# Reordering the softmax-mask, scaling and layer-norm steps of the last graphs on the vector and GpSimd engines

A Trainium2 kernel in raw Bass, reviewed for correctness before it was run.

## The reference

~~~python
import numpy as np
import jax
import jax.numpy as jnp
def _softmax(x, axis=-1):
    return jax.nn.softmax(x, axis=axis)
def _gelu(x):
    return jax.nn.gelu(x, approximate=True)
def _silu(x):
    return jax.nn.silu(x)
def _sigmoid(x):
    return jax.nn.sigmoid(x)
def _layernorm(x, axis=-1, eps=1e-05):
    m = jnp.mean(x, axis=axis, keepdims=True)
    v = jnp.var(x, axis=axis, keepdims=True)
    return (x - m) / jnp.sqrt(v + eps)
def _scatter_add(tgt, idx, src, axis=0):
    return tgt.at[idx].add(src)
def _segment_sum(src, seg, n):
    return jax.ops.segment_sum(src, seg, n)
kernel_name = 'mk_adj_resnorm_d1_adj_r2_a13a8f'
def setup_inputs(seed: int=0):
    np.random.seed(seed)
    _w = jnp.asarray
    def _rec_inputs():
        import jax
        import jax.numpy as jnp
        _gk = jax.random.key(seed)
        x = -0.0001538 + 1 * jax.random.normal(jax.random.fold_in(_gk, 1), (128, 128, 384), jnp.float32)
        _a = jax.random.bernoulli(jax.random.fold_in(_gk, 2), 0.0625, (128, 128, 128))
        _a = jnp.logical_or(_a, jnp.swapaxes(_a, -1, -2))
        _a = jnp.logical_or(_a, jnp.eye(128, dtype=bool))
        _af = _a.astype(jnp.float32)
        _af = _af * jax.random.uniform(jax.random.fold_in(_gk, 3), (128, 128, 128), jnp.float32, 0.05, 4.42607)
        adj = _af
        return (x, adj)
    x, adj = _rec_inputs()
    def _L0_gnn_setup():
        import jax, jax.numpy as jnp
        import numpy as np
        NUM_HEADS = 12
        HIDDEN = 384
        HEAD = HIDDEN // NUM_HEADS
        SCALE = HIDDEN ** (-0.5)
        key = jax.random.key(seed)
        ks = jax.random.split(key, 8)
        B, N = (16, 256)
        std = HIDDEN ** (-0.5)
        return {'x': jax.random.normal(ks[0], (B, N, HIDDEN), dtype=jnp.float32), 'encoding_bias': jax.random.normal(ks[1], (B, N, N), dtype=jnp.float32), 'Wq': jax.random.normal(ks[2], (HIDDEN, HIDDEN), dtype=jnp.float32) * std, 'Wk': jax.random.normal(ks[3], (HIDDEN, HIDDEN), dtype=jnp.float32) * std, 'Wv': jax.random.normal(ks[4], (HIDDEN, HIDDEN), dtype=jnp.float32) * std, 'bv': jax.random.normal(ks[5], (HIDDEN,), dtype=jnp.float32) * 0.01, 'Wo': jax.random.normal(ks[6], (HIDDEN, HIDDEN), dtype=jnp.float32) * std, 'bo': jax.random.normal(ks[7], (HIDDEN,), dtype=jnp.float32) * 0.01}
    _L0_gnn_all = _L0_gnn_setup()
    _L0_gnn_in = {k: v for k, v in _L0_gnn_all.items() if k in ('Wq', 'Wk', 'Wv', 'bv', 'Wo', 'bo')}
    del _L0_gnn_all
    return {'x': x, 'adj': adj, 'L0_gnn_Wq': _L0_gnn_in['Wq'], 'L0_gnn_Wk': _L0_gnn_in['Wk'], 'L0_gnn_Wv': _L0_gnn_in['Wv'], 'L0_gnn_bv': _L0_gnn_in['bv'], 'L0_gnn_Wo': _L0_gnn_in['Wo'], 'L0_gnn_bo': _L0_gnn_in['bo']}
def reference(x, adj, L0_gnn_Wq, L0_gnn_Wk, L0_gnn_Wv, L0_gnn_bv, L0_gnn_Wo, L0_gnn_bo):
    import jax
    import jax.numpy as jnp
    def _L0_gnn_ref(x, encoding_bias, Wq, Wk, Wv, bv, Wo, bo):
        import jax, jax.numpy as jnp
        import numpy as np
        NUM_HEADS = 12
        HIDDEN = 384
        HEAD = HIDDEN // NUM_HEADS
        SCALE = HIDDEN ** (-0.5)
        B, N, _ = x.shape
        q = (x @ Wq.T).reshape(B, N, NUM_HEADS, HEAD)
        k = (x @ Wk.T).reshape(B, N, NUM_HEADS, HEAD)
        v = (x @ Wv.T + bv).reshape(B, N, NUM_HEADS, HEAD)
        a = jnp.einsum('bnhd,bmhd->bhnm', q, k) * SCALE + encoding_bias[:, None, :, :]
        pad_mask = jnp.all(a == 0, axis=-1)
        a = jnp.where(pad_mask[..., None], -jnp.inf, a)
        a = jax.nn.softmax(a, axis=-1)
        a = jnp.nan_to_num(a)
        o = jnp.einsum('bhnm,bmhd->bnhd', a, v).reshape(B, N, HIDDEN)
        return o @ Wo.T + bo
    x = _layernorm(x + _L0_gnn_ref(x, adj, L0_gnn_Wq, L0_gnn_Wk, L0_gnn_Wv, L0_gnn_bv, L0_gnn_Wo, L0_gnn_bo), axis=-1)
    return x
_drawn_inputs = setup_inputs
def setup_inputs(seed=0):
    import zlib
    import numpy as np
    out = dict(_drawn_inputs(seed))
    spreads = {}
    factors = {'L0_gnn_bv': 5.273, 'L0_gnn_bo': 5.82}
    for name, (base, spread) in spreads.items():
        noise = np.random.default_rng([zlib.crc32(name.encode()), seed]).standard_normal(out[name].shape)
        drawn = base * np.exp(spread * noise) if base else spread * noise
        out[name] = jnp.asarray(drawn.astype(out[name].dtype))
    for name, factor in factors.items():
        out[name] = (out[name] * factor).astype(out[name].dtype)
    return out
~~~

## The kernel before

This version passed the check below.

~~~python
import concourse.bass as bass
from concourse import mybir
from contextlib import ExitStack
BATCH, N, HIDDEN, HEADS = 128, 128, 384, 12
HEAD = HIDDEN // HEADS
P = 128
CHUNKS = HIDDEN // P
ROWS = P // HEAD
QUAD = 4
QUADS = BATCH // QUAD
TOK = QUAD * N
QK = 2 * CHUNKS
HALF = HEADS // 2
SCALE = float(HIDDEN) ** -0.5
EPS = 1e-5
WARM_UP = 30
BIG = 3.0e38
LN_STEPS = 3
W_PARTS = ([(slice(k * P, (k + 1) * P), SCALE) for k in range(CHUNKS)] +
           [(slice(i * HIDDEN, (i + 1) * HIDDEN), 1.0) for i in range(1, 4)])
MASK_STEPS = 6
PAIR = 2 * N
PAIR_QUADS = (QUADS - 1,)
LAST = QUADS - 1
TAIL = BATCH - 10
def pair_blocks(n):
    return 2 * (n % CHUNKS), 2 * (n % CHUNKS) + 1
def pair_tokens(n):
    return slice(PAIR * (n // CHUNKS), PAIR * (n // CHUNKS + 1))
def home(t):
    return 1 if t == BATCH - 1 else 0
def in_spare(t):
    return t <= TAIL and t % 2 == 0
def attention_kernel(nc, x, xT, adj, wq_t, wk_t, wv_t, wo_t, bv, bo, out):
    f32 = mybir.dt.float32
    f32r = mybir.dt.float32r
    ACT = mybir.ActivationFunctionType
    ALU = mybir.AluOpType
    AX = mybir.AxisListType
    ctx = ExitStack()
    with ctx:
        def sb(name, shape, dt=f32):
            return ctx.enter_context(nc.sbuf_tensor(name, shape, dt))
        def bank(name):
            return ctx.enter_context(nc.psum_tensor(name, [P, 512], f32))
        def sem(name):
            return ctx.enter_context(nc.semaphore(name))
        x_sb = [sb(f"x_sb{p}", [P, QUAD, HIDDEN]) for p in range(2)]
        adj_sb = [sb(f"adj_sb{p}", [P, QUAD, N]) for p in range(2)]
        xT_raw = sb("xT_raw", [P, CHUNKS, TOK])
        xT_hi = [sb(f"xT_hi{p}", [P, CHUNKS, TOK], f32r) for p in range(2)]
        xT_lo = [sb(f"xT_lo{p}", [P, CHUNKS, TOK], f32r) for p in range(2)]
        qkT = [sb(f"qkT{p}", [P, QK, TOK]) for p in range(2)]
        v_sb = [sb(f"v_sb{p}", [P, QUAD, HIDDEN]) for p in range(2)]
        neg_a = [sb(f"neg_a{p}", [P, HEADS, N]) for p in range(2)]
        neg_max = [sb(f"neg_max{p}", [P, HEADS]) for p in range(2)]
        row_sum = [sb(f"row_sum{p}", [P, HEADS]) for p in range(2)]
        probs = [sb(f"probs{p}", [P, HEADS, N]) for p in range(2)]
        fold = sb("fold", [P, HEADS, N // 2])
        neg_sum = sb("neg_sum", [P, HEADS])
        live = sb("live", [P, HEADS])
        inv_sum = sb("inv_sum", [P, HEADS])
        row_scale = sb("row_scale", [P, HEADS])
        pT = [sb(f"pT{p}", [P, HEADS, N]) for p in range(2)]
        oT_hi = sb("oT_hi", [P, CHUNKS, N], f32r)
        oT_lo = sb("oT_lo", [P, CHUNKS, N], f32r)
        y_sb = sb("y_sb", [P, HIDDEN])
        stats = sb("stats", [P, 6])
        mean_var = sb("mean_var", [P, 2])
        var_eps = sb("var_eps", [P, 1])
        minus_half = sb("minus_half", [P, 1])
        inv_std = sb("inv_std", [P, 1])
        out_sb = sb("out_sb", [P, QUAD, HIDDEN])
        w_raw = sb("w_raw", [P, CHUNKS, 4 * HIDDEN])
        w_hi = sb("w_hi", [P, CHUNKS, 4 * HIDDEN], f32r)
        w_lo = sb("w_lo", [P, CHUNKS, 4 * HIDDEN], f32r)
        bv_sb = sb("bv_sb", [P, HIDDEN])
        bo_sb = sb("bo_sb", [P, HIDDEN])
        ident = sb("ident", [P, P])
        score_bank = ctx.enter_context(nc.psum_tensor("score_bank", [P, ROWS, 512], f32))
        spare = score_bank[:, 0:CHUNKS, HIDDEN:512]
        pT_bank = [bank(f"pT_bank{i}") for i in range(2)]
        turn_bank = [bank(f"turn_bank{i}") for i in range(2)]
        w_loaded = [sem(f"w_loaded_{name}") for name in "qkvo"]
        b_loaded = sem("b_loaded")
        xT_loaded = sem("xT_loaded")
        x_loaded = [sem(f"x_loaded{p}") for p in range(2)]
        adj_loaded = [sem(f"adj_loaded{p}") for p in range(2)]
        out_stored = [sem(f"out_stored{b}") for b in range(QUAD)]
        ident_steps = sem("ident_steps")
        w_hi_done = sem("w_hi_done")
        w_lo_done = sem("w_lo_done")
        xT_hi_done = sem("xT_hi_done")
        xT_lo_done = sem("xT_lo_done")
        qk_psum = sem("qk_psum")
        qk_done = sem("qk_done")
        v_psum = sem("v_psum")
        v_done = sem("v_done")
        scores_psum = sem("scores_psum")
        neg_a_done = sem("neg_a_done")
        exp_done = sem("exp_done")
        fold_done = sem("fold_done")
        mask_steps = sem("mask_steps")
        scale_done = sem("scale_done")
        probs_done = sem("probs_done")
        pT_psum = sem("pT_psum")
        pT_done = sem("pT_done")
        oT_psum = sem("oT_psum")
        oT_hi_done = sem("oT_hi_done")
        oT_lo_done = sem("oT_lo_done")
        y_psum = sem("y_psum")
        y_read = sem("y_read")
        ln_steps = sem("ln_steps")
        inv_std_done = sem("inv_std_done")
        out_done = sem("out_done")
        xb_done = sem("xb_done")
        block = ctx.enter_context(nc.Block())
        @block.sync
        def _(sp):
            for b in range(QUAD):
                sp.sem_inc(out_stored[b], 16)
            def load_x(q):
                sp.dma_start(x_sb[q % 2][:, :, :], x[bass.ds(QUAD * q, QUAD), :, :]
                             .rearrange("b n f -> n b f")).then_inc(x_loaded[q % 2], 16)
            def load_adj(q):
                sp.dma_start(adj_sb[q % 2][:, :, :], adj[bass.ds(QUAD * q, QUAD), :, :]
                             .rearrange("b n m -> n b m")).then_inc(adj_loaded[q % 2], 16)
            def load_xT(q):
                sp.dma_start(xT_raw[:, :, :], xT[bass.ds(q, 1), :, :, :]
                             .rearrange("q p c t -> p (q c) t")).then_inc(xT_loaded, 16)
            load_xT(0)
            for i, w in enumerate((wq_t, wk_t, wv_t, wo_t)):
                sp.dma_start(w_raw[:, :, i * HIDDEN:(i + 1) * HIDDEN],
                             w.rearrange("(c p) o -> p c o", p=P)).then_inc(w_loaded[i], 16)
            for vec, tile in ((bv, bv_sb), (bo, bo_sb)):
                sp.dma_start(tile[:, :], vec.rearrange("(a f) -> a f", a=1).broadcast_to([P, HIDDEN]))\
                  .then_inc(b_loaded, 16)
            load_adj(0)
            load_adj(1)
            sp.wait_ge(xT_lo_done, CHUNKS)
            load_xT(1)
            load_x(0)
            load_x(1)
            sp.wait_ge(xT_lo_done, 2 * CHUNKS)
            load_xT(2)
            for q in range(QUADS):
                for b in range(QUAD):
                    if b == 2 and q + 3 < QUADS:
                        sp.wait_ge(xT_lo_done, CHUNKS * (q + 3))
                        load_xT(q + 3)
                    sp.wait_ge(out_done, QUAD * q + b + 1)
                    sp.dma_start(out[bass.ds(QUAD * q + b, 1), :, :].rearrange("b n f -> n (b f)"),
                                 out_sb[:, b, :]).then_inc(out_stored[b], 16)
                    if b == 1 and q + 2 < QUADS:
                        sp.wait_ge(neg_a_done, 16 * q + 16)
                        load_adj(q + 2)
                if q + 2 < QUADS:
                    load_x(q + 2)
            for b in range(QUAD):
                sp.wait_ge(out_stored[b], 16 * (QUADS + 1))
        @block.tensor
        def _(pe):
            def split_product(dst, stat_hi, stat_lo, mov_hi, mov_lo):
                for c in range(CHUNKS):
                    nc.tensor.matmul(dst, stat_hi(c), mov_hi(c), start=(c == 0), stop=False)
                    nc.tensor.matmul(dst, stat_hi(c), mov_lo(c), start=False, stop=False)
                    last = nc.tensor.matmul(dst, stat_lo(c), mov_hi(c), start=False, stop=(c == CHUNKS - 1))
                return last
            def project_qk(q, n, turn):
                p = q % 2
                if q not in PAIR_QUADS:
                    split_product(turn_bank[turn][:, :],
                                  lambda c: w_hi[:, c, n * P:(n + 1) * P], lambda c: w_lo[:, c, n * P:(n + 1) * P],
                                  lambda c: xT_hi[p][:, c, :], lambda c: xT_lo[p][:, c, :]).then_inc(qk_psum, 1)
                    return
                tok = pair_tokens(n)
                for i, k in enumerate(pair_blocks(n)):
                    last = split_product(turn_bank[turn][:, i * PAIR:(i + 1) * PAIR],
                                         lambda c: w_hi[:, c, k * P:(k + 1) * P],
                                         lambda c: w_lo[:, c, k * P:(k + 1) * P],
                                         lambda c: xT_hi[p][:, c, tok], lambda c: xT_lo[p][:, c, tok])
                last.then_inc(qk_psum, 1)
            def project_v(t, turn):
                p, tok = (t // QUAD) % 2, slice((t % QUAD) * N, (t % QUAD + 1) * N)
                split_product(turn_bank[turn][:, 0:HIDDEN],
                              lambda c: xT_hi[p][:, c, tok], lambda c: xT_lo[p][:, c, tok],
                              lambda c: w_hi[:, c, 2 * HIDDEN:3 * HIDDEN],
                              lambda c: w_lo[:, c, 2 * HIDDEN:3 * HIDDEN]).then_inc(v_psum, 1)
            def scores(t):
                p, tok = (t // QUAD) % 2, slice((t % QUAD) * N, (t % QUAD + 1) * N)
                if t > 0:
                    pe.wait_ge(neg_a_done, 4 * t)
                for c in range(CHUNKS):
                    for r in range(ROWS):
                        row = slice(HEAD * r, HEAD * (r + 1))
                        last = nc.tensor.matmul(score_bank[:, r, c * N:(c + 1) * N], qkT[p][row, c, tok],
                                                qkT[p][row, CHUNKS + c, tok], start=True, stop=True)
                        if c == CHUNKS - 1:
                            last.then_inc(scores_psum, 1)
            def transpose_probs(t, pair):
                pe.wait_ge(probs_done, 2 * t + pair + 1)
                for r in range(2):
                    trio = 2 * pair + r
                    if pair == 1:
                        pe.wait_ge(pT_done, 4 * t + r + 1)
                    for c in range(CHUNKS):
                        last = nc.tensor.transpose(pT_bank[r][:, c * N:(c + 1) * N],
                                                   probs[t % 2][:, 3 * trio + c, :], ident[:, :])
                    last.then_inc(pT_psum, 1)
            def attend(t):
                p, b = (t // QUAD) % 2, t % QUAD
                pe.wait_ge(v_done, t + 1)
                pe.wait_ge(pT_done, 4 * t + 4)
                if in_spare(t):
                    pe.wait_ge(neg_a_done, 4 * (t + 2))
                for c in range(CHUNKS):
                    for r in range(ROWS):
                        h, part = ROWS * c + r, slice(HEAD * r, HEAD * (r + 1))
                        if in_spare(t):
                            dst = score_bank[part, c, HIDDEN:512]
                        else:
                            dst = turn_bank[home(t)][part, c * N:(c + 1) * N]
                        last = nc.tensor.matmul(dst, v_sb[p][:, b, HEAD * h:HEAD * (h + 1)],
                                                pT[t % 2][:, CHUNKS * r + c, :], start=True, stop=True)
                last.then_inc(oT_psum, 1)
            def project_out(t):
                pe.wait_ge(oT_lo_done, t + 1)
                split_product(turn_bank[home(t)][:, 0:HIDDEN],
                              lambda c: oT_hi[:, c, :], lambda c: oT_lo[:, c, :],
                              lambda c: w_hi[:, c, 3 * HIDDEN:4 * HIDDEN],
                              lambda c: w_lo[:, c, 3 * HIDDEN:4 * HIDDEN]).then_inc(y_psum, 1)
            def wait_y_read(t):
                pe.wait_ge(y_read, t + 2)
            def first_half(q):
                t, kn = QUAD * q, QK * (q + 1)
                if q > 0:
                    wait_y_read(t - 2)
                    attend(t - 1)
                attend(t)
                scores(t + 2)
                transpose_probs(t + 1, 0)
                pe.wait_ge(qk_done, kn + 3)
                project_v(t + 2, 1)
                if q > 0:
                    project_out(t - 1)
                transpose_probs(t + 1, 1)
                pe.wait_ge(v_done, t + 3)
                project_v(t + 3, 1)
                wait_y_read(t - 1)
                project_qk(q + 1, 3, 0)
                pe.wait_ge(oT_lo_done, t + 1)
                scores(t + 3)
                transpose_probs(t + 2, 0)
                pe.wait_ge(v_done, t + 4)
                project_qk(q + 1, 4, 1)
                pe.wait_ge(qk_done, kn + 4)
                project_out(t)
                transpose_probs(t + 2, 1)
                pe.wait_ge(qk_done, kn + 5)
                project_qk(q + 1, 5, 1)
            def second_half(q):
                t, kn, ka = QUAD * q, QK * (q + 1), QK * (q + 2)
                wait_y_read(t)
                attend(t + 1)
                attend(t + 2)
                pe.wait_ge(qk_done, kn + 6)
                scores(t + 4)
                transpose_probs(t + 3, 0)
                project_v(t + 4, 1)
                project_out(t + 1)
                transpose_probs(t + 3, 1)
                pe.wait_ge(v_done, t + 5)
                project_v(t + 5, 1)
                pe.wait_ge(xT_lo_done, CHUNKS * (q + 3))
                wait_y_read(t + 1)
                project_qk(q + 2, 0, 0)
                pe.wait_ge(oT_lo_done, t + 3)
                scores(t + 5)
                transpose_probs(t + 4, 0)
                pe.wait_ge(v_done, t + 6)
                project_qk(q + 2, 1, 1)
                pe.wait_ge(qk_done, ka + 1)
                project_out(t + 2)
                transpose_probs(t + 4, 1)
                pe.wait_ge(qk_done, ka + 2)
                project_qk(q + 2, 2, 1)
            def last_graphs():
                t, k = TAIL, QK * LAST
                wait_y_read(t - 2)
                attend(t - 1)
                attend(t)
                pe.wait_ge(qk_done, k)
                scores(t + 2)
                transpose_probs(t + 1, 0)
                project_v(t + 2, 1)
                project_out(t - 1)
                transpose_probs(t + 1, 1)
                pe.wait_ge(v_done, t + 3)
                project_v(t + 3, 1)
                wait_y_read(t - 1)
                project_out(t)
                pe.wait_ge(oT_lo_done, t + 1)
                scores(t + 3)
                wait_y_read(t)
                attend(t + 1)
                transpose_probs(t + 2, 0)
                pe.wait_ge(xT_lo_done, CHUNKS * QUADS)
                pe.wait_ge(v_done, t + 4)
                project_qk(LAST, 0, 1)
                project_out(t + 1)
                transpose_probs(t + 2, 1)
                for i in range(2, 5):
                    wait_y_read(t + i - 1)
                    attend(t + i)
                    if i == 4:
                        pe.wait_ge(qk_done, k + 3)
                    scores(t + i + 2)
                    transpose_probs(t + i + 1, 0)
                    pe.wait_ge(qk_done, k + i - 1)
                    project_v(t + i + 2, 1)
                    project_out(t + i)
                    transpose_probs(t + i + 1, 1)
                    pe.wait_ge(v_done, t + i + 3)
                    project_qk(LAST, i - 1, 1)
                wait_y_read(t + 4)
                attend(t + 5)
                scores(t + 7)
                transpose_probs(t + 6, 0)
                pe.wait_ge(qk_done, k + 4)
                project_qk(LAST, 4, 1)
                project_out(t + 5)
                transpose_probs(t + 6, 1)
                pe.wait_ge(qk_done, k + 5)
                project_qk(LAST, 5, 1)
                pe.wait_ge(qk_done, k + 6)
                scores(t + 8)
                wait_y_read(t + 5)
                attend(t + 6)
                transpose_probs(t + 7, 0)
                project_v(t + 7, 1)
                project_out(t + 6)
                transpose_probs(t + 7, 1)
                scores(t + 9)
                wait_y_read(t + 6)
                attend(t + 7)
                transpose_probs(t + 8, 0)
                pe.wait_ge(v_done, t + 8)
                project_v(t + 8, 1)
                project_out(t + 7)
                transpose_probs(t + 8, 1)
                pe.wait_ge(v_done, t + 9)
                project_v(t + 9, 1)
                wait_y_read(t + 7)
                attend(t + 8)
                transpose_probs(t + 9, 0)
                transpose_probs(t + 9, 1)
                project_out(t + 8)
                attend(t + 9)
                project_out(t + 9)
            pe.wait_ge(ident_steps, 2)
            for _ in range(WARM_UP):
                nc.tensor.transpose(turn_bank[0][:, 0:P], ident[:, :], ident[:, :])
            pe.wait_ge(xT_lo_done, CHUNKS)
            for k in range(QK):
                if k <= CHUNKS:
                    pe.wait_ge(w_lo_done, k + 1)
                if k >= 2:
                    pe.wait_ge(qk_done, k - 1)
                project_qk(0, k, k % 2)
            pe.wait_ge(qk_done, QK)
            scores(0)
            pe.wait_ge(w_lo_done, len(W_PARTS))
            project_v(0, 0)
            project_v(1, 1)
            scores(1)
            pe.wait_ge(xT_lo_done, 2 * CHUNKS)
            pe.wait_ge(v_done, 2)
            project_qk(1, 0, 1)
            project_qk(1, 1, 0)
            pe.wait_ge(qk_done, QK + 1)
            project_qk(1, 2, 1)
            transpose_probs(0, 0)
            transpose_probs(0, 1)
            pe.wait_ge(qk_done, QK + 2)
            for q in range(LAST - 2):
                first_half(q)
                second_half(q)
            first_half(LAST - 2)
            last_graphs()
        @block.scalar
        def _(act):
            def keep_xT_hi(q, c):
                act.wait_ge(xT_loaded, 16 * q + 16)
                nc.scalar.activation(xT_hi[q % 2][:, c, :], xT_raw[:, c, :], ACT.Copy).then_inc(xT_hi_done, 1)
            def keep_w_hi(part):
                cols, factor = W_PARTS[part]
                act.wait_ge(w_loaded[cols.start // HIDDEN], 16)
                nc.scalar.activation(w_hi[:, :, cols], w_raw[:, :, cols], ACT.Copy, scale=factor)\
                    .then_inc(w_hi_done, 1)
            def keep_qk(q, n, turn):
                act.wait_ge(qk_psum, QK * q + n + 1)
                if q not in PAIR_QUADS:
                    nc.scalar.activation(qkT[q % 2][:, n, :], turn_bank[turn][:, :], ACT.Copy)\
                        .then_inc(qk_done, 1)
                    return
                blocks = pair_blocks(n)
                nc.scalar.activation(qkT[q % 2][:, blocks[0]:blocks[1] + 1, pair_tokens(n)],
                                     turn_bank[turn][:, :].rearrange("p (k n) -> p k n", k=2), ACT.Copy)\
                    .then_inc(qk_done, 1)
            def exp_trio(t, trio):
                act.wait_ge(neg_a_done, 4 * t + trio + 1)
                for u in range(CHUNKS * trio, CHUNKS * (trio + 1)):
                    last = nc.scalar.activation(probs[t % 2][:, u, :], neg_a[t % 2][:, u, :], ACT.Exp,
                                                bias=neg_max[t % 2][:, u:u + 1], scale=-1.0,
                                                accum_out=row_sum[t % 2][:, u:u + 1])
                last.then_inc(exp_done, 1)
            def keep_pT(t, trio):
                act.wait_ge(pT_psum, 4 * t + trio + 1)
                nc.scalar.activation(pT[t % 2][:, CHUNKS * trio:CHUNKS * (trio + 1), :],
                                     pT_bank[trio % 2][:, 0:HIDDEN].rearrange("p (c n) -> p c n", c=CHUNKS),
                                     ACT.Copy).then_inc(pT_done, 1)
            def keep_oT_hi(t):
                act.wait_ge(oT_psum, t + 1)
                act.wait_ge(y_psum, t)
                if in_spare(t):
                    act.wait_ge(neg_a_done, 4 * (t + 3))
                src = spare if in_spare(t) else turn_bank[home(t)][:, 0:HIDDEN].rearrange("p (c n) -> p c n", c=CHUNKS)
                nc.scalar.activation(oT_hi[:, :, :], src, ACT.Copy).then_inc(oT_hi_done, 1)
            def graph(t):
                q, b = t // QUAD, t % QUAD
                has_after = q + 2 < QUADS
                more, more2 = t + 1 < BATCH, t + 2 < BATCH
                tail = t >= TAIL
                if t > TAIL:
                    keep_oT_hi(t)
                elif t > 0 and t % 2 == 0:
                    keep_oT_hi(t - 1)
                if b == 1 and not tail:
                    keep_qk(q + 1, 3, 0)
                if b == 3 and not tail:
                    keep_qk(q + 2, 0, 0)
                if more:
                    keep_pT(t + 1, 0)
                    keep_pT(t + 1, 1)
                if more2:
                    exp_trio(t + 2, 0)
                    exp_trio(t + 2, 1)
                if b == 1 and not tail:
                    keep_qk(q + 1, 4, 1)
                if b == 3 and not tail:
                    keep_qk(q + 2, 1, 1)
                if t == TAIL + 1:
                    keep_qk(LAST, 0, 1)
                if t == TAIL + 5:
                    keep_qk(LAST, 4, 1)
                if more2:
                    exp_trio(t + 2, 2)
                if t == BATCH - 3:
                    exp_trio(t + 2, 3)
                if more:
                    keep_pT(t + 1, 2)
                    keep_pT(t + 1, 3)
                if in_spare(t):
                    keep_oT_hi(t)
                if t < BATCH - 3:
                    exp_trio(t + 2, 3)
                if b == 0 and has_after:
                    act.wait_ge(v_psum, t + 4)
                    keep_xT_hi(q + 2, 0)
                    keep_xT_hi(q + 2, 1)
                if b == 1 and not tail:
                    keep_qk(q + 1, 5, 1)
                if b == 3 and not tail:
                    keep_qk(q + 2, 2, 1)
                if t == TAIL + 2:
                    keep_qk(LAST, 1, 1)
                if t == TAIL + 3:
                    keep_qk(LAST, 2, 1)
                if t == TAIL + 4:
                    keep_qk(LAST, 3, 1)
                if t == TAIL + 5:
                    keep_qk(LAST, 5, 1)
                if b == 1 and has_after:
                    keep_xT_hi(q + 2, 2)
            for c in range(CHUNKS):
                keep_xT_hi(0, c)
            for part in range(4):
                keep_w_hi(part)
            for k in range(QK):
                keep_qk(0, k, k % 2)
                if k < 2:
                    keep_w_hi(4 + k)
                if k >= CHUNKS:
                    keep_xT_hi(1, k - CHUNKS)
            for trio in range(4):
                exp_trio(0, trio)
            keep_qk(1, 0, 1)
            for trio in range(2):
                exp_trio(1, trio)
            keep_qk(1, 1, 0)
            keep_pT(0, 0)
            keep_pT(0, 1)
            keep_qk(1, 2, 1)
            keep_pT(0, 2)
            keep_pT(0, 3)
            for trio in range(2, 4):
                exp_trio(1, trio)
            for t in range(BATCH):
                graph(t)
        @block.vector
        def _(dve):
            def keep_xT_lo(q, c):
                dve.wait_ge(xT_hi_done, CHUNKS * q + c + 1)
                nc.vector.tensor_tensor(xT_lo[q % 2][:, c, :], xT_raw[:, c, :],
                                        xT_hi[q % 2][:, c, :].bitcast(f32), ALU.subtract).then_inc(xT_lo_done, 1)
            def keep_w_lo(part):
                dve.wait_ge(w_hi_done, part + 1)
                cols, factor = W_PARTS[part]
                nc.vector.scalar_tensor_tensor(out=w_lo[:, :, cols], in0=w_raw[:, :, cols],
                                               scalar=factor,
                                               in1=w_hi[:, :, cols].bitcast(f32), op0=ALU.mult,
                                               op1=ALU.subtract).then_inc(w_lo_done, 1)
            def keep_v(t, turn):
                dve.wait_ge(v_psum, t + 1)
                nc.vector.tensor_tensor(v_sb[(t // QUAD) % 2][:, t % QUAD, :], turn_bank[turn][:, 0:HIDDEN],
                                        bv_sb[:, :], ALU.add).then_inc(v_done, 1)
            def bias_trio(t, trio):
                q, b = t // QUAD, t % QUAD
                if b == 0 and trio == 0:
                    dve.wait_ge(adj_loaded[q % 2], 16 * (q // 2 + 1))
                dve.wait_ge(scores_psum, 4 * t + trio + 1)
                for c in range(CHUNKS):
                    u = CHUNKS * trio + c
                    last = nc.vector.tensor_tensor_reduce(
                        out=neg_a[t % 2][:, u, :], in0=score_bank[:, trio, c * N:(c + 1) * N],
                        in1=adj_sb[q % 2][:, b, :], scale=-1.0, scalar=BIG, op0=ALU.add, op1=ALU.min,
                        accum_out=neg_max[t % 2][:, u:u + 1])
                last.then_inc(neg_a_done, 1)
            def mask_sum(t, half):
                u = slice(HALF * half, HALF * (half + 1))
                dve.wait_ge(fold_done, 2 * t + half + 1)
                nc.vector.tensor_reduce(neg_sum[:, u], fold[:, u, :], AX.X, ALU.add).then_inc(mask_steps, 1)
            def mask_reciprocal(t, half):
                u = slice(HALF * half, HALF * (half + 1))
                dve.wait_ge(exp_done, 4 * t + 2 * half + 2)
                nc.vector.reciprocal(inv_sum[:, u], row_sum[t % 2][:, u]).then_inc(mask_steps, 1)
            def mask_live(t, half):
                u = slice(HALF * half, HALF * (half + 1))
                dve.wait_ge(mask_steps, MASK_STEPS * t + 3 * half + 1)
                nc.vector.tensor_tensor(live[:, u], neg_max[t % 2][:, u], neg_sum[:, u],
                                        ALU.logical_or).then_inc(mask_steps, 1)
            def mask_scale(t, half):
                u = slice(HALF * half, HALF * (half + 1))
                dve.wait_ge(mask_steps, MASK_STEPS * t + 3 * half + 3)
                nc.vector.tensor_tensor(row_scale[:, u], live[:, u], inv_sum[:, u], ALU.mult)\
                    .then_inc(scale_done, 1)
            def mask_half(t, half):
                for step in (mask_sum, mask_reciprocal, mask_live, mask_scale):
                    step(t, half)
            def keep_oT_lo(t):
                dve.wait_ge(oT_hi_done, t + 1)
                src = spare if in_spare(t) else turn_bank[home(t)][:, 0:HIDDEN].rearrange("p (c n) -> p c n", c=CHUNKS)
                nc.vector.tensor_tensor(oT_lo[:, :, :], src, oT_hi[:, :, :].bitcast(f32), ALU.subtract)\
                    .then_inc(oT_lo_done, 1)
            def residual(t):
                dve.wait_ge(xb_done, t + 1)
                dve.wait_ge(y_psum, t + 1)
                nc.vector.tensor_tensor(y_sb[:, :], turn_bank[home(t)][:, 0:HIDDEN],
                                        x_sb[(t // QUAD) % 2][:, t % QUAD, :], ALU.add).then_inc(y_read, 1)
            def statistics(t):
                dve.wait_ge(y_read, t + 2)
                nc.vector.bn_stats(stats[:, :], y_sb[:, :]).then_inc(ln_steps, 1)
            def mean_variance(t):
                dve.wait_ge(ln_steps, LN_STEPS * t + 1)
                nc.vector.bn_aggr(mean_var[:, :], stats[:, :]).then_inc(ln_steps, 1)
            def add_eps(t):
                dve.wait_ge(ln_steps, LN_STEPS * t + 2)
                nc.vector.tensor_scalar(var_eps[:, :], mean_var[:, 1:2], EPS, None, ALU.add)\
                    .then_inc(ln_steps, 1)
            def normalise(t):
                dve.wait_ge(inv_std_done, t + 1)
                dve.wait_ge(out_stored[t % QUAD], 16 * (t // QUAD) + 16)
                nc.vector.tensor_scalar(out_sb[:, t % QUAD, :], y_sb[:, :], mean_var[:, 0:1], inv_std[:, 0:1],
                                        ALU.subtract, ALU.mult).then_inc(out_done, 1)
            def norm_steps(t):
                residual(t)
                statistics(t)
                mean_variance(t)
                add_eps(t)
            def graph(t):
                q, b = t // QUAD, t % QUAD
                has_after = q + 2 < QUADS
                bias_first = t in (TAIL + 1, TAIL + 6)
                g = t if t > TAIL else t - 1
                if g >= 0 and not in_spare(g) and not bias_first:
                    keep_oT_lo(g)
                for trio in range(4):
                    bias_trio(t + 2, trio)
                if bias_first:
                    keep_oT_lo(g)
                if t == TAIL + 1:
                    normalise(TAIL)
                if b == 1 and has_after:
                    keep_xT_lo(q + 2, 0)
                if b == 2 and has_after:
                    keep_xT_lo(q + 2, 2)
                if b % 2 == 0 and t <= TAIL:
                    keep_v(t + 2, 1)
                if TAIL + 2 <= t <= TAIL + 4:
                    keep_v(t + 2, 1)
                if t == TAIL + 6:
                    keep_v(t + 1, 1)
                mask_half(t + 2, 0)
                if g >= 0:
                    norm_steps(g)
                if b == 1 and has_after:
                    keep_xT_lo(q + 2, 1)
                if in_spare(t):
                    keep_oT_lo(t)
                if b % 2 == 0 and t <= TAIL:
                    keep_v(t + 3, 1)
                if t < TAIL + 6:
                    if g >= 0:
                        normalise(g)
                    mask_half(t + 2, 1)
                if t == TAIL:
                    norm_steps(t)
            def last_graphs():
                t = BATCH - 3
                mask_sum(t + 1, 1)
                for trio in range(4):
                    bias_trio(t + 2, trio)
                for step in (mask_reciprocal, mask_live, mask_scale):
                    step(t + 1, 1)
                keep_oT_lo(t)
                keep_v(t + 1, 1)
                mask_half(t + 2, 0)
                normalise(t - 1)
                dve.wait_ge(out_done, t)
                norm_steps(t)
                keep_v(t + 2, 1)
                mask_half(t + 2, 1)
                normalise(t)
                keep_oT_lo(t + 1)
                norm_steps(t + 1)
                keep_oT_lo(t + 2)
                normalise(t + 1)
                dve.wait_ge(out_done, t + 2)
                norm_steps(t + 2)
                normalise(t + 2)
            dve.sem_inc(y_read, 1)
            for c in range(CHUNKS):
                keep_xT_lo(0, c)
            for part in range(len(W_PARTS)):
                keep_w_lo(part)
            for c in range(CHUNKS):
                keep_xT_lo(1, c)
            dve.wait_ge(b_loaded, 32)
            for trio in range(4):
                bias_trio(0, trio)
            keep_v(0, 0)
            keep_v(1, 1)
            mask_half(0, 0)
            for trio in range(4):
                bias_trio(1, trio)
            mask_half(0, 1)
            mask_half(1, 0)
            mask_half(1, 1)
            for t in range(BATCH - 3):
                graph(t)
            last_graphs()
        @block.gpsimd
        def _(pool):
            def add_bo(t):
                q = t // QUAD
                if t % QUAD == 0:
                    pool.wait_ge(x_loaded[q % 2], 16 * (q // 2 + 1))
                nc.gpsimd.tensor_tensor(x_sb[q % 2][:, t % QUAD, :], x_sb[q % 2][:, t % QUAD, :], bo_sb[:, :],
                                        ALU.add).then_inc(xb_done, 1)
            def fold_half(t, half):
                u = slice(HALF * half, HALF * (half + 1))
                pool.wait_ge(neg_a_done, 4 * t + 2 * half + 2)
                nc.gpsimd.tensor_tensor(fold[:, u, :], neg_a[t % 2][:, u, 0:N // 2],
                                        neg_a[t % 2][:, u, N // 2:N], ALU.add).then_inc(fold_done, 1)
            def scale_half(t, half):
                u = slice(HALF * half, HALF * (half + 1))
                pool.wait_ge(scale_done, 2 * t + half + 1)
                nc.gpsimd.tensor_tensor(probs[t % 2][:, u, :], probs[t % 2][:, u, :],
                                        row_scale[:, u].unsqueeze(2).broadcast_to([P, HALF, N]),
                                        ALU.mult).then_inc(probs_done, 1)
            def inverse_std(t):
                pool.wait_ge(ln_steps, LN_STEPS * t + 3)
                nc.gpsimd.tensor_tensor(inv_std[:, :], var_eps[:, :], minus_half[:, :], ALU.pow)\
                    .then_inc(inv_std_done, 1)
            def graph(t):
                g = t if t > TAIL else t - 1
                fold_half(t + 2, 0)
                fold_half(t + 2, 1)
                scale_half(t + 2, 0)
                if g >= 0:
                    inverse_std(g)
                    add_bo(g + 1)
                if t < BATCH - 4:
                    scale_half(t + 2, 1)
                if t == TAIL:
                    inverse_std(t)
                    add_bo(t + 1)
            def last_graphs():
                t = BATCH - 3
                fold_half(t + 2, 0)
                pool.wait_ge(mask_steps, MASK_STEPS * (t + 1) + 4)
                fold_half(t + 2, 1)
                scale_half(t + 1, 1)
                scale_half(t + 2, 0)
                inverse_std(t)
                scale_half(t + 2, 1)
                add_bo(t + 1)
                inverse_std(t + 1)
                add_bo(t + 2)
                inverse_std(t + 2)
            nc.gpsimd.memset(ident[:, :], 0.0).then_inc(ident_steps, 1)
            pool.wait_ge(ident_steps, 1)
            nc.gpsimd.affine_select(out=ident[:, :], in_=ident[:, :], compare_op=ALU.not_equal, fill=1.0,
                                    base=0, pattern=[[-1, P]], channel_multiplier=1).then_inc(ident_steps, 1)
            nc.gpsimd.memset(minus_half[:, :], -0.5).then_inc(ident_steps, 1)
            pool.wait_ge(ident_steps, 3)
            pool.wait_ge(b_loaded, 32)
            add_bo(0)
            for t in range(2):
                for half in range(2):
                    fold_half(t, half)
                for half in range(2):
                    scale_half(t, half)
            for t in range(BATCH - 3):
                graph(t)
            last_graphs()
_OUT = "out_dram"
def kernel(x, adj, L0_gnn_Wq, L0_gnn_Wk, L0_gnn_Wv, L0_gnn_bv, L0_gnn_Wo, L0_gnn_bo):
    import numpy as np
    import concourse.bacc as bacc
    from concourse.bass_utils import run_bass_kernel_spmd
    x_quads = np.asarray(x).reshape(QUADS, QUAD, N, CHUNKS, P)
    arrays = {
        "x_dram": np.ascontiguousarray(x),
        "xT_dram": np.ascontiguousarray(x_quads.transpose(0, 4, 3, 1, 2)).reshape(QUADS, P, CHUNKS, TOK),
        "adj_dram": np.ascontiguousarray(adj),
        "wq_t_dram": np.ascontiguousarray(np.asarray(L0_gnn_Wq).T),
        "wk_t_dram": np.ascontiguousarray(np.asarray(L0_gnn_Wk).T),
        "wv_t_dram": np.ascontiguousarray(np.asarray(L0_gnn_Wv).T),
        "wo_t_dram": np.ascontiguousarray(np.asarray(L0_gnn_Wo).T),
        "bv_dram": np.ascontiguousarray(L0_gnn_bv), "bo_dram": np.ascontiguousarray(L0_gnn_bo),
    }
    nc = bacc.Bacc("TRN2", target_bir_lowering=False, num_devices=1)
    args = [nc.dram_tensor(name, a.shape, mybir.dt.from_np(a.dtype), kind="ExternalInput").ap()
            for name, a in arrays.items()]
    out = nc.dram_tensor(_OUT, (BATCH, N, HIDDEN), mybir.dt.float32, kind="ExternalOutput").ap()
    attention_kernel(nc, *args, out)
    r = run_bass_kernel_spmd(nc, [arrays], core_ids=[0])
    return r.results[0][_OUT]
~~~

## The change

The end of the pipeline is a dependent chain from the last graph's probabilities to its output, so the second half of graph 127's probabilities should be ready as early as possible. The vector engine now computes that half's row scale directly after normalising graph 124, ahead of graph 125's layer-norm steps and graph 127's value projection. GpSimd applies the scale before it computes graph 125's inverse standard deviation, so the tensor engine can begin the last transposes sooner.

~~~diff
--- before.py
+++ after.py
@@ -635,12 +635,12 @@
                 keep_oT_lo(t)
                 keep_v(t + 1, 1)
                 mask_half(t + 2, 0)
                 normalise(t - 1)
+                mask_half(t + 2, 1)
                 dve.wait_ge(out_done, t)
                 norm_steps(t)
                 keep_v(t + 2, 1)
-                mask_half(t + 2, 1)
                 normalise(t)
                 keep_oT_lo(t + 1)
                 norm_steps(t + 1)
                 keep_oT_lo(t + 2)
@@ -711,10 +711,10 @@
                 pool.wait_ge(mask_steps, MASK_STEPS * (t + 1) + 4)
                 fold_half(t + 2, 1)
                 scale_half(t + 1, 1)
                 scale_half(t + 2, 0)
+                scale_half(t + 2, 1)
                 inverse_std(t)
-                scale_half(t + 2, 1)
                 add_bo(t + 1)
                 inverse_std(t + 1)
                 add_bo(t + 2)
                 inverse_std(t + 2)
~~~

## The check

The check is the build for the chip, then a run in the instruction-level simulator with its race detector on. The run must end, and the outputs must be finite and agree with the reference within bounds. The ways it can end:

A. it passes
B. a data race: two accesses to the same memory (SBUF, PSUM or DRAM) that nothing orders, a PSUM bank conflict among them
C. a semaphore race: a wait that different increments can meet, or an increment or clear that is not ordered with a wait and can change what the wait sees
D. deadlock or hang: instructions wait on each other for ever, whether the build finds the cycle, the simulator stops, or the run times out
E. NaN or inf turns up in an output or on the way
F. wrong values: finite, but they differ from the reference by more than the check allows
G. a read of memory that was never written or still holds another tile's data, or an access out of bounds
H. the build refuses the kernel: no space, an operand or instruction that the hardware rules do not allow, or a check of the builder such as low-precision accumulation
I. the chip stops the program with an error

## The review, before the run

Both moves fall in the two `last_graphs` functions with t = 125. Everything earlier is unchanged and passed before.

**Deadlock.** The vector engine now needs `fold_done` 256 and `exp_done` 512 before `norm_steps(125)`.
- `fold_half(127,1)` waits for `mask_steps` 6·126+4 = 760, which is `mask_sum(126,1)`, the first line of the vector `last_graphs`.
- `exp_trio(127,3)` runs in ScalarE `graph(125)`. It follows `keep_oT_hi(125)` and `keep_pT(126,0)`/`keep_pT(126,1)`. Those need `attend(125)`, `project_out(124)` and `transpose_probs(126,0)`, and none of these needs the moved steps.
- GpSimd's `scale_half(127,1)` waits for `scale_done` 256, now produced before `norm_steps(125)`. `inverse_std(125)` then waits for `ln_steps` 378. The two orders agree, so there is no cycle.

**Counts.** `mask_steps` goes 757–759 for (126,0), 760–762 for (126,1), 763–765 for (127,0) and 766–768 for (127,1). The waits of 766 in `mask_live` and 768 in `mask_scale` fit. `scale_done` and `probs_done` still increment in graph and half order. No semaphore is cleared.

**Buffers found safe.**
- `fold` half 1 is protected by the explicit wait for 760.
- `inv_sum`, `live` and `neg_sum` are used on the vector engine only, and its `mask_steps` waits order each write, read and rewrite.
- `probs[1]` half 1 is scaled after `exp_done` 512, through `scale_done`.
- `y_sb` keeps `dve.wait_ge(out_done, t)` before `residual(125)`.
- `inv_std` is rewritten only after `ln_steps` 378, which follows `normalise(124)` on the vector queue.
- The order of `turn_bank` and `pT_bank` traffic is unchanged.

**`row_scale`, the least trusted place.** It is a single buffer. `mask_scale(t,half)` on the vector engine writes it, and `scale_half(t,half)` on GpSimd reads it. `scale_done` orders write before read. Nothing explicit orders the read before the next graph's write to the same half.

In the main loop `fold_done` supplies that order. `fold_half(t+1,·)` follows both `scale_half(t,·)` on GpSimd, so the next `mask_sum` has seen the reads finish. The tail breaks this: GpSimd runs `fold_half(127,1)` and only then `scale_half(126,1)`. Hence `fold_done` 256 says nothing about the read of `row_scale[:, 6:12]` for graph 126.

In the old order the missing edge came from `keep_v(127,1)`, placed ahead of `mask_half(127,1)`. It waits for `v_psum` 128. `project_v(127)` follows `transpose_probs(126,1)`, which waits for `probs_done` 254, the completion of `scale_half(126,1)`. The move puts the mask half ahead of that wait.

The other vector-engine waits before the new `mask_scale(127,1)` do not replace it:
- `exp_done` 512: `exp_trio(127,3)` is issued before `keep_pT(126,2)` because of `if t == BATCH - 3`, so ScalarE has seen only `transpose_probs(126,0)`, hence `probs_done` 253.
- `v_psum` 127: `project_v(126)` precedes `transpose_probs(126,1)`.
- `oT_hi_done` 126: this comes from `attend(125)`, earlier still.
- `inv_std_done` 125: `inverse_std(124)` is in GpSimd `graph(124)`, before the deferred scale.
- `out_stored[0]` 512: this is the store of graph 120.
- `mask_steps` and `fold_done` 255: the first is the vector engine's own, the second precedes the read.

The write of `row_scale[:, 6:12]` for graph 127 and GpSimd's read of the same bytes for graph 126 are therefore unordered. Several vector instructions lie between `mask_scale(126,1)` and `mask_scale(127,1)`, so GpSimd will probably finish in time and the values may come out right. That is timing and not a semaphore edge; the Trainium skill's architecture overview says engines run in parallel and synchronise only through semaphores. A race detector that follows semaphore order reports it.

The numerics, shapes and operands are the same instructions as before.

Chances: A 10%, B 84%, C 2%, D 2%, E 0.5%, F 1%, G 0.3%, H 0.1%, I 0.1%.

Forecast: B

## The result

The version failed with a data race.

~~~text
RaceCondition: Single-core race (core 0)
WRITE(row_scale) without proper synchronization with prior op READ(row_scale) which is Pool instruction #769, but this WRITE is only synchronized with Pool instructions through #768.
Prior Instruction I-22791 :  PL TensorTensor wait:S[scale_done]>=254 out=[dt.float32@probs0_set+768:[[1536, 128], [1, 768]]] in=[dt.float32@probs0_set+768:[[1536, 128], [1, 768]], dt.float32@row_scale_set+6:[[12, 128], [1, 6], [0, 128]]] op=AluOpType.mult  update:S[probs_done]++1
Current Instruction I-21308 : DVE TensorTensor wait:S[mask_steps]>=768 out=[dt.float32@row_scale_set+6:[[12, 128], [1, 6]]] in=[dt.float32@live_set+6:[[12, 128], [1, 6]], dt.float32@inv_sum_set+6:[[12, 128], [1, 6]]] op=AluOpType.mult  update:S[scale_done]++1
~~~

## The repair

A later version passed the same check. Against the failing version:

~~~diff
--- before.py
+++ after.py
@@ -636,6 +636,7 @@
                 keep_v(t + 1, 1)
                 mask_half(t + 2, 0)
                 normalise(t - 1)
+                dve.wait_ge(probs_done, 2 * (t + 1) + 2)
                 mask_half(t + 2, 1)
                 dve.wait_ge(out_done, t)
                 norm_steps(t)
~~~

## Why

**The fault.** `row_scale` is a single buffer. `mask_scale(t, half)` on the vector engine writes one half of it, and `scale_half(t, half)` on GpSimd reads that half. `scale_done` orders each write before its read. No semaphore wait was written for the other direction, the read of one graph before the write of the next.

**Why it normally holds.** In the main loop GpSimd runs `fold_half(t + 2, 0)` and `fold_half(t + 2, 1)` after both scale halves of the previous graph. The next `mask_sum` waits on `fold_done`, so it inherits the fact that the earlier reads are over.

In the last graphs GpSimd runs `fold_half(t + 2, 1)` and then `scale_half(t + 1, 1)`, with t = 125. The fold of graph 127's second half now precedes the read for graph 126's second half, so `fold_done` 256 no longer covers that read.

**What covered it before the change.** `keep_v(t + 2, 1)` stood ahead of `mask_half(t + 2, 1)` and waits for `v_psum` 128. `project_v(127)` comes after `transpose_probs(126, 1)` on the tensor engine, and that waits for `probs_done` 254. The increment to 254 is the completion of `scale_half(126, 1)`. Moving `mask_half(t + 2, 1)` above `keep_v(t + 2, 1)` removed this indirect edge.

**The message.** The prior instruction waits for `scale_done` 254 = 2·126 + 2 and reads `row_scale_set+6`. It is `scale_half(126, 1)`. The writer waits for `mask_steps` 768 = 6·127 + 3 + 3 and writes `row_scale_set+6`. It is `mask_scale(127, 1)`.

The write is known to follow Pool only through #768, and the read is #769. That fits the code order, in which `fold_half(127, 1)` stands directly before `scale_half(126, 1)`. The vector engine has seen the fold finish, but not the read one instruction later.

Only the second half is affected. `fold_half(127, 0)` comes after `scale_half(126, 0)`, which GpSimd runs in `graph(124)`, so `fold_done` 255 covers the first half.

**The repair.** The only line added is `dve.wait_ge(probs_done, 2 * (t + 1) + 2)`, ahead of `mask_half(t + 2, 1)`. With t = 125 it waits for 254. GpSimd alone increments `probs_done`, in graph and half order, so 254 means that `scale_half(126, 1)` has completed.

This cures the fault: it adds the missing read-before-write edge and keeps the new order of work. It cannot close a cycle. `scale_half(126, 1)` needs `scale_done` 254 from `mask_scale(126, 1)`, which stands earlier in the vector engine's code. The fold ahead of it needs `mask_steps` 760, from `mask_sum(126, 1)`, and `neg_a_done` 512, from `bias_trio(127, 3)`, both also earlier.

The GpSimd move of `scale_half(t + 2, 1)` ahead of `inverse_std(t)` plays no part. It stays in the version that passed.

**Not settled.** The message does not show whether the simulated values would have been wrong. The number 769 is not reproduced here by a count of Pool instructions; the wait values and offsets identify the pair.

## On a chip

Harm is possible but not certain: if GpSimd were late, some or all of graph 126's second-half probabilities (indices 6 to 11 of the `HEADS` axis) would be scaled by graph 127's factors, silently. The Trainium skill's architecture overview says engines run in parallel and synchronise only through semaphores, and the code has no such edge here. Several vector instructions lie between the two `mask_scale` calls, so the timing may hide the fault, and no chip run is shown.

## The review in hindsight

The forecast was right, and the review named the same buffer, half, writer and reader as the message. The deciding step was to ask what ordered the read of `row_scale` before its next write, given that "Nothing explicit orders the read before the next graph's write to the same half."

It then found the two implicit carriers. `fold_done` serves the main loop but fails in the tail, because the fold there precedes the deferred scale. `v_psum` 128 served the old tail, and the move put the mask half ahead of it.

Checking the vector engine's remaining waits one by one turned the suspicion into a finding. In particular, `exp_done` 512 is reached with only `probs_done` 253 implied, because `exp_trio(127,3)` is issued before `keep_pT(126,2)`. The recount shows no real flaw.

## What to carry to other kernels

When a step is moved ahead of a wait, list every buffer the step overwrites and ask which wait proved that the old readers were done. The wait may belong to an unrelated step that was only passed on the way, as `keep_v` was here. Check the loop tail separately: an order that holds in the steady loop, such as scale before the next fold, may be reversed there. If only an indirect chain orders a single buffer's reuse, wait directly on the reader's completion semaphore, as the repair does, after checking that the reader does not depend on anything behind the new wait.
